# A change to a kernel

A Trainium2 kernel in raw Bass. Each change is traced through the code before it is run; then its result is given, and at the end why.

## The inputs

From the reference program:

~~~python
kernel_name = 'mk_perceiver_d1_seqx_r4_c975f2'
~~~

The reference program's inputs, by name, type and shape:

~~~text
x: float32 [1, 256, 256]
ctx_1024: float32 [1, 4096, 256]
L0_attn_w_attn: float32 [768, 256]
L0_attn_w_proj: float32 [256, 256]
L0_ffn_Wg: float32 [8, 256]
L0_ffn_W1: float32 [8, 512, 256]
L0_ffn_W2: float32 [8, 256, 512]
L0_ffn_W3: float32 [8, 512, 256]
~~~

## The kernel

This version passes the check below. Parts that the changes do not touch are left out, as marked.

~~~python
import math
from contextlib import ExitStack
import concourse.bass as bass
import concourse.mybir as mybir
FP32 = mybir.dt.float32
FP32R = mybir.dt.float32r
ALU = mybir.AluOpType
ACT = mybir.ActivationFunctionType
AX = mybir.AxisListType
P = 128
T, C, S = 256, 256, 4096
TB, KC = T // P, C // P
CH = 512
NCH = S // CH
NT = CH // P
NH, HD = 16, 16
HPT = P // HD
NO = NH // HPT
E, H, CAP = 8, 512, 32
KH = H // P
EG = E // 4
EPS = 1e-5
MASKED = -1e30
TAKEN = -3e38
SLOPES = [2.0 ** (-0.5 * (h + 1)) for h in range(NH)]
WARM_BEFORE_NORM_0 = 9
WARM_BEFORE_NORM_2 = 8
WARM_PER_ROUND = 4
S_TILES = [(i, b) for i in range(NCH - 3) for b in range(TB)] + [(i, b) for b in range(TB) for i in range(NCH - 3, NCH)]
P_TILES = [(0, 0), (1, 0)] + [t for i in range(2, NCH) for t in ((i, 0), (i - 2, 1))] + [(NCH - 2, 1), (NCH - 1, 1)]
S_AT = {t: n for n, t in enumerate(S_TILES)}
P_AT = {t: n for n, t in enumerate(P_TILES)}
SB, PB, KB = 4, 3, 5
POOL_V_LO = 3
NU = 3 * 4
def unit(n):
    rnd, r = divmod(n, 4)
    return (0, [(o, u) for o in range(NO) for u in range(2)], P, r) if rnd == 0 else \
        (1, [(rnd - 1, u) for u in range(2)], 2 * P, r)
ACT_COPIES = (3, 5, 7, 8)
DVE_COPIES = tuple(n for n in range(NU) if n not in ACT_COPIES)
def build(nc, x, ctx_t, ctx_v, w_qkv, w_proj, w_gate, w_up, w_down, out):
    es = ExitStack()
    with es:
        def sem(name):
            return es.enter_context(nc.semaphore(name))
        cursor = [(nc.sbuf_base + 63) // 64 * 64]
        def at(name, shape, offset, dtype=FP32):
            return nc.alloc_sbuf_tensor_at(name, shape, dtype, offset=offset)
        def region(size):
            first = cursor[0]
            cursor[0] += (size * 4 + 63) // 64 * 64
            return first
        def sb(name, shape, dtype=FP32):
            return at(name, shape, region(math.prod(shape[1:])), dtype)
        x_sb = sb("x_sb", [P, TB, C])
        wqkv_sb = sb("wqkv_sb", [P, KC, 3 * C])
        wproj_sb = sb("wproj_sb", [P, NO, C])
        wg_sb = sb("wg_sb", [P, KC, E])
        ident = sb("ident", [P, P])
        power = sb("power", [P, 1])
        headmask = sb("headmask", [P, HPT])
        qmask = sb("qmask", [P, 2])
        onespad = sb("onespad", [P, 3 * HD])
        slot_no = sb("slot_no", [P, CAP])
        stats = sb("stats", [P, TB, 6])
# ... lines 67 to 69 left out
        xn = sb("xn", [P, TB, C])
        xnT = sb("xnT", [P, KC, T])
        chunkneg = sb("chunkneg", [P, TB, NCH])
        negmax = sb("negmax", [P, TB])
# ... lines 74 to 99 left out
        def carve(name, shape, region_at):
            first = region_at[0]
            region_at[0] += (math.prod(shape[1:]) * 4 + 63) // 64 * 64
            return at(name, shape, first)
        k_T = carve("k_T", [P, NO, T], over_v)
# ... lines 105 to 107 left out
        att_T = [att_T0[:, :, :], att_T1[:, 0], att_T1[:, 1]]
# ... lines 109 to 112 left out
        over_bias_end = cursor[0]
        y_T = sb("y_T", [P, NO, T])
        UW = 32 * NH // 2
        vpad = sb("vpad", [P, TB, 2 * (UW + HD)])
        v_slots = [vpad[:, b].rearrange("p (u n) -> p u n", u=2)[:, :, 0:UW].rearrange(
            "p u (m d) -> p u m d", d=32)[:, :, :, 0:HD] for b in range(TB)]
        nmax = sb("nmax", [P, NU, 4])
        r_T = at("r_T", [P, NO, T], split_probs + PB * CH * 4)
        over_v = [over_v_first]
        rel = sb("rel", [P, 3 * P])
# ... lines 123 to 142 left out
        banks = [es.enter_context(nc.psum_tensor(f"bank{i}", [P, 512], FP32)) for i in range(8)]
        s_bank, t_bank, o_bank = banks[0:4], [banks[4], banks[5], banks[0]], banks[6:8]
        ln_ps = [banks[i][:, 0:C].rearrange("p (k t) -> p k t", k=KC) for i in (2, 7)]
        k_ps, q_ps = ([banks[i][:, 0:C].rearrange("p (m t) -> p m t", m=2) for i in pair] for pair in ((1, 4), (0, 5)))
        v_ps = [banks[i][:, 0:C] for i in (4, 7)]
        as_bank, at_bank = banks[0:4], banks[6:8]
        y_bank = [[banks[4], banks[5]], [banks[5], banks[4]]]
        proj_ps = [banks[4][:, C:2 * C], banks[3][:, 0:C]]
        router_ps = [banks[i][0:E, 0:T] for i in (0, 3)]
        place_ps = [banks[1][:, 0:TB * E], banks[4][:, 0:TB * E]]
        xg_ps = [banks[3][:, 0:E * CAP], banks[2][:, 0:E * CAP]]
        scatter_ps = banks[0][:, :].rearrange("p (g b t) -> p g b t", g=EG, b=TB)
        up_ps = [[banks[4], banks[5]], [banks[6], banks[7]]]
        hT_ps = [banks[1], banks[0]]
        down_ps = [banks[2][:, 0:C], banks[3][:, 0:C]]
        moe_ps = [banks[4][:, 0:C], banks[5][:, 0:C]]
        x_loaded = sem("x_loaded")
        k_loaded = [sem(f"k_loaded{j}") for j in range(KB)]
# ... lines 161 to 169 left out
        power_ready = sem("power_ready")
        consts_ready = sem("consts_ready")
        qmask_ready = sem("qmask_ready")
        dve_step = sem("dve_step")
# ... lines 174 to 176 left out
        xnT_in_psum = sem("xnT_in_psum")
        xnT_ready = sem("xnT_ready")
        q_hi_ready = sem("q_hi_ready")
        q_lo_ready = sem("q_lo_ready")
# ... lines 181 to 188 left out
        negmax_ready = sem("negmax_ready")
        probs_ready = sem("probs_ready")
        probsT_in_psum = sem("probsT_in_psum")
        p_hi_ready = sem("p_hi_ready")
        p_lo_ready = sem("p_lo_ready")
        values_ready = sem("values_ready")
        qkv_in_psum = sem("qkv_in_psum")
        q_ready = [sem(f"q_ready{b}") for b in range(TB)]
        k_ready = sem("k_ready")
        vpad_ready = sem("vpad_ready")
        rel_step = sem("rel_step")
        rel_ready = sem("rel_ready")
        bias_ready = sem("bias_ready")
        vzero_ready = sem("vzero_ready")
        ascores_ready = sem("ascores_ready")
        biased_ready = sem("biased_ready")
        aprobs_ready = sem("aprobs_ready")
        aprobsT_in_psum = sem("aprobsT_in_psum")
        copied_act = sem("copied_act")
        copied_dve = sem("copied_dve")
        y_in_psum = sem("y_in_psum")
        y_T_ready = sem("y_T_ready")
        proj_ready = sem("proj_ready")
        x_added = sem("x_added")
        router_in_psum = sem("router_in_psum")
        taken_zeroed = sem("taken_zeroed")
        top_ready = sem("top_ready")
# ... lines 216 to 242 left out
        def wait_copied(eng, n):
            if n in ACT_COPIES:
                eng.wait_ge(copied_act, ACT_COPIES.index(n) + 1)
            else:
                eng.wait_ge(copied_dve, DVE_COPIES.index(n) + 1)
        block = es.enter_context(nc.Block())
        @block.sync
        def _(sync):
# ... lines 251 to 257 left out
            for i in range(NCH - KB, NCH):
                sync.dma_start(v_in[:, i], ctx_v[i]).then_inc(v_loaded[i], 16)
            sync.dma_start(wqkv_sb[:, :, :], w_qkv).then_inc(wqkv_loaded, 16)
            sync.dma_start(wproj_sb[:, :, :], w_proj).then_inc(wproj_loaded, 16)
            sync.dma_start(wg_sb[:, :, :], w_gate).then_inc(wg_loaded, 16)
# ... lines 263 to 274 left out
        def _(pool):
# ... lines 276 to 280 left out
            def rstd_of(n, b):
                pool.wait_ge(vareps_ready, TB * n + b + 1)
                nc.gpsimd.tensor_tensor(rstd[:, b:b + 1], vareps[:, b:b + 1], power[:, :],
                                        ALU.pow).then_inc(rstd_ready, 1)
# ... lines 285 to 296 left out
            nc.gpsimd.memset(taken[:, 0:1], 0.0).then_inc(taken_zeroed, 1)
            nc.gpsimd.memset(headmask[:, :], HD ** -0.5).then_inc(const_step, 1)
            nc.gpsimd.iota(slot_no[:, :], pattern=[[2, CAP]], base=2, channel_multiplier=0,
                           allow_small_or_imprecise_dtypes=True).then_inc(consts_ready, 1)
            pool.wait_ge(const_step, 2)
            nc.gpsimd.affine_select(out=headmask[:, :], in_=headmask[:, :], compare_op=ALU.is_ge, fill=0.0, base=0,
                                    pattern=[[-HD, HPT]], channel_multiplier=1).then_inc(const_step, 1)
            pool.wait_ge(const_step, 3)
            nc.gpsimd.affine_select(out=headmask[:, :], in_=headmask[:, :], compare_op=ALU.is_ge, fill=0.0,
                                    base=HD - 1, pattern=[[HD, HPT]],
                                    channel_multiplier=-1).then_inc(consts_ready, 1)
            nc.gpsimd.memset(vpad[:, :, :], 0.0).then_inc(vzero_ready, 1)
            nc.gpsimd.memset(onespad[:, :], 0.0).then_inc(const_step, 1)
            pool.wait_ge(const_step, 4)
            nc.gpsimd.memset(onespad[:, HD:2 * HD], 1.0).then_inc(consts_ready, 1)
            nc.gpsimd.memset(v_hi[:, :, :, C:C + 1].bitcast(FP32), 1.0).then_inc(v_ones_ready, 1)
            nc.gpsimd.memset(v_hi[:, :, :, C + 1:C + 2].bitcast(FP32), 0.0).then_inc(v_ones_ready, 1)
            def bias_heads(first, end):
                for h in range(first, end):
                    nc.gpsimd.tensor_scalar(bias[:, h], rel[:, :], SLOPES[h], None, ALU.mult).then_inc(bias_ready, 1)
            def split_v_hi(i):
                pool.wait_ge(v_loaded[i], 16)
                nc.gpsimd.tensor_copy(v_hi[:, i, :, 0:C], v_in[:, i]).then_inc(v_hi_ready, 1)
            def split_v_lo(i):
                pool.wait_ge(v_hi_ready, i + 1)
                for n in range(NT):
                    last = nc.gpsimd.tensor_tensor(v_lo[:, i, n], v_in[:, i, n], v_hi[:, i, n, 0:C].bitcast(FP32),
                                                   ALU.subtract)
                last.then_inc(v_lo_ready, 1)
# ... lines 326 to 349 left out
        def _(dve):
            steps = [0]
            def step(ins):
                steps[0] += 1
                ins.then_inc(dve_step, 1)
                dve.wait_ge(dve_step, steps[0])
            def norm_stats(b):
                step(nc.vector.bn_stats(stats[:, b], x_sb[:, b]))
                step(nc.vector.bn_aggr(meanvar[:, b], stats[:, b]))
                nc.vector.tensor_scalar(vareps[:, b:b + 1], meanvar[:, b, 1:2], EPS, None,
                                        ALU.add).then_inc(vareps_ready, 1)
            def norm_apply(n, b):
                dve.wait_ge(rstd_ready, TB * n + b + 1)
                nc.vector.tensor_scalar(xn[:, b], x_sb[:, b], meanvar[:, b, 0:1], rstd[:, b:b + 1], ALU.subtract,
                                        ALU.mult).then_inc(xn_ready, 1)
# ... lines 365 to 378 left out
            def split_k_lo(i):
                dve.wait_ge(k_hi_ready, i + 1)
                nc.vector.tensor_tensor(k_lo[i % KB][:, :, :], k_in[i % KB][:, :, :],
                                        k_hi[i % KB][:, :, :].bitcast(FP32),
                                        ALU.subtract).then_inc(k_lo_ready, 2)
            def split_v_lo(i):
                dve.wait_ge(v_lo_ready, i)
                dve.wait_ge(v_hi_ready, i + 1)
                nc.vector.tensor_tensor(v_lo[:, i], v_in[:, i], v_hi[:, i, :, 0:C].bitcast(FP32),
                                        ALU.subtract).then_inc(v_lo_ready, 1)
            def chunk_max(i, b):
                n = S_AT[i, b]
                dve.wait_ge(scores_kept_s, n + 1)
                nc.vector.tensor_reduce(chunkneg[:, b, i:i + 1], scores_sb[:, b, i], AX.X, ALU.max,
                                        negate=True).then_inc(chunkmax_ready, 1)
            def row_max(b):
                dve.wait_ge(chunkmax_ready, S_AT[NCH - 1, b] + 1)
                nc.vector.tensor_reduce(negmax[:, b:b + 1], chunkneg[:, b], AX.X, ALU.min).then_inc(negmax_ready, 1)
            def lo_of(i, b):
                h = P_AT[i, b]
                dve.wait_ge(p_hi_ready, h + 1)
                nc.vector.tensor_tensor(p_lo[:, h % PB].rearrange("p n q -> p (n q)"), t_bank[h % PB][:, :],
                                        p_hi[:, h % PB].rearrange("p n q -> p (n q)").bitcast(FP32),
                                        ALU.subtract).then_inc(p_lo_ready, 1)
            def add_attention(b):
                dve.wait_ge(values_ready, P_AT[NCH - 1, b] + 1)
                step(nc.vector.reciprocal(rdenom[:, b:b + 1], o_bank[b][:, C:C + 1]))
                step(nc.vector.scalar_tensor_tensor(x_sb[:, b], o_bank[b][:, 0:C], rdenom[:, b:b + 1], x_sb[:, b],
                                                    ALU.mult, ALU.add))
# ... lines 408 to 429 left out
            lo_of(*P_TILES[TB * NCH - 3])
            dve.wait_ge(consts_ready, 3)
            nc.vector.tensor_reduce(qmask[:, :], headmask[:, :].rearrange("p (r u) -> p u r", u=2), AX.X,
                                    ALU.add).then_inc(qmask_ready, 1)
            lo_of(*P_TILES[TB * NCH - 2])
            add_attention(0)
            norm_stats(0)
            lo_of(*P_TILES[TB * NCH - 1])
            norm_apply(1, 0)
            add_attention(1)
            norm_stats(1)
            norm_apply(1, 1)
            def bias_unit(n):
                b, heads, keys, r = unit(n)
                dve.wait_ge(ascores_ready, n // 4 + 1)
                dve.wait_ge(bias_ready, NH)
                if n >= 4:
                    dve.wait_ge(aprobsT_in_psum, n - 3)
                at = (1 - b) * 2 * P
                for m, (o, u) in enumerate(heads):
                    last = nc.vector.tensor_tensor_reduce(
                        out=att[:, n % 4, m * keys:(m + 1) * keys], in0=as_bank[r][:, m * keys:(m + 1) * keys],
                        in1=bias[:, HPT * o + 2 * r + u, at:at + keys], scale=-1.0, scalar=-MASKED, op0=ALU.add,
                        op1=ALU.min, accum_out=nmax[:, n, m:m + 1])
                last.then_inc(biased_ready, 1)
            def copy_transposed(n):
                dve.wait_ge(aprobsT_in_psum, n + 1)
                nc.vector.tensor_copy(att_T[n // 4][:, n % 4], at_bank[n % 2][:, :]).then_inc(copied_dve, 1)
            def normalize_y(o, b):
                cols = slice(b * P, (b + 1) * P)
                dve.wait_ge(y_in_psum, TB * b + o + 1)
                step(nc.vector.reciprocal(r_T[:, o, cols], y_bank[b][o][:, P:2 * P]))
                nc.vector.tensor_tensor(y_T[:, o, cols], y_bank[b][o][:, 0:P], r_T[:, o, cols],
                                        ALU.mult).then_inc(y_T_ready, 1)
            def add_projected(b):
                dve.wait_ge(proj_ready, b + 1)
                nc.vector.tensor_tensor(x_sb[:, b], proj_ps[b], x_sb[:, b], ALU.add).then_inc(x_added, 1)
                dve.wait_ge(x_added, b + 1)
                norm_stats(b)
            for n in range(4):
                bias_unit(n)
            dve.wait_ge(qkv_in_psum, 5)
            dve.wait_ge(qmask_ready, 1)
            nc.vector.tensor_scalar(q_m[:, 0, :, P:2 * P], q_ps[1], qmask[:, 0:1], None, ALU.mult)
            nc.vector.tensor_scalar(q_m[:, 1, :, P:2 * P], q_ps[1], qmask[:, 1:2], None, ALU.mult).then_inc(q_ready[1], 1)
            copy_transposed(0)
            bias_unit(4)
            copy_transposed(1)
            bias_unit(5)
            copy_transposed(2)
            bias_unit(6)
            bias_unit(7)
            copy_transposed(4)
            normalize_y(0, 0)
            normalize_y(1, 0)
            bias_unit(8)
            bias_unit(9)
            copy_transposed(6)
            bias_unit(10)
            bias_unit(11)
            add_projected(0)
            copy_transposed(9)
            normalize_y(0, 1)
            copy_transposed(10)
            norm_apply(2, 0)
            copy_transposed(11)
            normalize_y(1, 1)
            add_projected(1)
            norm_apply(2, 1)
            dve.wait_ge(router_in_psum, 1)
            for r in range(CAP // 8):
                best = top[:, 8 * r:8 * r + 8]
                left = router_ps[0] if r == 0 else work[:, :]
                nc.vector.max(best, left).then_inc(top_ready, 1)
                dve.wait_ge(top_ready, r + 1)
# ... lines 505 to 507 left out
            dve.wait_ge(taken_zeroed, 1)
            step(nc.vector.tensor_scalar(taken[:, 1:], work[:, :], TAKEN / 2, None, ALU.is_le))
            nc.vector.tensor_tensor_scan(place[:, 0], taken[:, 0:T], taken[:, 1:], 1.0, ALU.add,
                                         ALU.add).then_inc(place_ready, 1)
# ... lines 512 to 520 left out
            dve.wait_ge(wsum_ready, 1)
            step(nc.vector.reciprocal(wsum[:, :], wsum[:, :]))
            nc.vector.tensor_scalar(place[:, 1], expd[:, :], wsum[:, :], None, ALU.mult).then_inc(weight_ready, 1)
            dve.wait_ge(place_in_psum, 2)
# ... lines 525 to 538 left out
        def _(scalar):
            def norm_T(n, b):
                scalar.wait_ge(xnT_in_psum, TB * n + b + 1)
                nc.scalar.activation(xnT[:, :, b * P:(b + 1) * P], ln_ps[b], ACT.Copy).then_inc(xnT_ready, 1)
            def split_k_hi(i):
                scalar.wait_ge(k_loaded[i % KB], 16 * (i // KB + 1))
                nc.scalar.activation(k_hi[i % KB][:, :, :], k_in[i % KB][:, :, :], ACT.Copy).then_inc(k_hi_ready, 1)
            def keep_scores(i, b):
                n = S_AT[i, b]
                scalar.wait_ge(scores_in_psum, n + 1)
                nc.scalar.activation(scores_sb[:, b, i], s_bank[n % SB][:, :], ACT.Copy).then_inc(scores_kept_s, 1)
            def exps(i, b):
                scalar.wait_ge(negmax_ready, b + 1)
                scalar.wait_ge(scores_kept_s, S_AT[i, b] + 1)
                nc.scalar.activation(scores_sb[:, b, i], scores_sb[:, b, i], ACT.Exp,
                                     bias=negmax[:, b:b + 1]).then_inc(probs_ready, 1)
            def hi_of(i, b):
                h = P_AT[i, b]
                scalar.wait_ge(probsT_in_psum, h + 1)
                nc.scalar.activation(p_hi[:, h % PB].rearrange("p n q -> p (n q)"), t_bank[h % PB][:, :],
                                     ACT.Copy).then_inc(p_hi_ready, 1)
            split_k_hi(0)
            for b in range(TB):
                scalar.wait_ge(xnT_in_psum, b + 1)
                nc.scalar.activation(q_hi[:, :, b * P:(b + 1) * P], ln_ps[b], ACT.Copy).then_inc(q_hi_ready, 1)
            split_k_hi(1)
            for i in range(NCH - 3):
                keep_scores(i, 0)
                split_k_hi(i + 2 if i < NCH - 4 else NCH - 1)
                keep_scores(i, 1)
                if i == NCH - 5:
# ... lines 570 to 581 left out
            for h in range(2, TB * NCH):
                hi_of(*P_TILES[h])
                if h + 2 < TB * NCH:
                    exps(*P_TILES[h + 2])
            norm_T(1, 0)
            def copy_v(b):
                scalar.wait_ge(qkv_in_psum, 3 * b + 3)
                nc.scalar.activation(v_slots[b], v_ps[b].rearrange("p (u m d) -> p u m d", u=2, d=HD),
                                     ACT.Copy).then_inc(vpad_ready, 1)
            def copy_k(b):
                scalar.wait_ge(qkv_in_psum, 3 * b + 1)
                nc.scalar.activation(k_T[:, :, b * P:(b + 1) * P], k_ps[b], ACT.Copy).then_inc(k_ready, 1)
            def exp_unit(n):
                b, heads, keys, r = unit(n)
                scalar.wait_ge(biased_ready, n + 1)
                for m in range(len(heads)):
                    here = att[:, n % 4, m * keys:(m + 1) * keys]
                    last = nc.scalar.activation(here, here, ACT.Exp, bias=nmax[:, n, m:m + 1], scale=-1.0)
                last.then_inc(aprobs_ready, 1)
            def copy_transposed(n):
                scalar.wait_ge(aprobsT_in_psum, n + 1)
                nc.scalar.activation(att_T[n // 4][:, n % 4], at_bank[n % 2][:, :], ACT.Copy).then_inc(copied_act, 1)
            copy_k(0)
            scalar.wait_ge(qkv_in_psum, 2)
            scalar.wait_ge(qmask_ready, 1)
            nc.scalar.activation(q_m[:, 0, :, 0:P], q_ps[0], ACT.Copy, scale=qmask[:, 0:1])
            nc.scalar.activation(q_m[:, 1, :, 0:P], q_ps[0], ACT.Copy, scale=qmask[:, 1:2]).then_inc(q_ready[0], 1)
            scalar.wait_ge(vzero_ready, 1)
            copy_v(0)
            norm_T(1, 1)
            exp_unit(0)
            copy_k(1)
            exp_unit(1)
            copy_v(1)
            exp_unit(2)
            exp_unit(3)
            exp_unit(4)
            copy_transposed(3)
            exp_unit(5)
            exp_unit(6)
            copy_transposed(5)
            exp_unit(7)
            exp_unit(8)
            copy_transposed(7)
            exp_unit(9)
            copy_transposed(8)
            exp_unit(10)
            exp_unit(11)
            for b in range(TB):
                norm_T(2, b)
            scalar.wait_ge(xn_ready, 3 * TB)
            nc.scalar.activation(xn_hi, xn[:, :, :], ACT.Copy).then_inc(xn_hi_ready, 1)
            scalar.wait_ge(router_in_psum, 2)
            scalar.wait_ge(negtop_ready, 1)
            nc.scalar.activation(expd[:, :], router_ps[1], ACT.Exp, bias=negtop[:, :]).then_inc(expd_ready, 1)
            scalar.wait_ge(xg_in_psum, 1)
            nc.scalar.activation(xg_T[:, 0], xg_ps[0], ACT.Copy).then_inc(xg0_ready, 1)
            def silu(g):
                scalar.wait_ge(gate_in_psum, g + 1)
                nc.scalar.activation(act[:, g], up_ps[g][0][:, :], ACT.Silu).then_inc(silu_ready, 1)
            def copy_hidden(g):
                scalar.wait_ge(hT_in_psum, g + 1)
                nc.scalar.activation(h_T[:, g].rearrange("p k n -> p (k n)"), hT_ps[g][:, :],
                                     ACT.Copy).then_inc(hT_ready, 1)
            silu(0)
            silu(1)
            copy_hidden(0)
            scalar.wait_ge(scatter_in_psum, 1)
            nc.scalar.activation(scatter[:, :, :, :], scatter_ps, ACT.Copy).then_inc(scatter_ready, 1)
            copy_hidden(1)
        @block.tensor
        def _(pe):
            def norm_T(n, b):
                pe.wait_ge(xn_ready, TB * n + b + 1)
                for k in range(KC):
                    last = nc.tensor.transpose(ln_ps[b][:, k], xn[:, b, k * P:(k + 1) * P], ident[:, :])
                last.then_inc(xnT_in_psum, 1)
            def keep_warm(bank, times):
                for _ in range(times):
                    nc.tensor.matmul(bank[:, 0:P], ident[:, :], ident[:, :], start=True, stop=True)
            pe.wait_ge(ident_ready, 1)
            keep_warm(banks[7], WARM_BEFORE_NORM_0)
            norm_T(0, 0)
            norm_T(0, 1)
            def scores_of(i, b):
                n = S_AT[i, b]
# ... lines 668 to 684 left out
            def transpose_of(i, b):
                h = P_AT[i, b]
                pe.wait_ge(probs_ready, h + 1)
                if h >= PB:
                    pe.wait_ge(p_lo_ready, h - PB + 1)
                for n in range(NT):
                    last = nc.tensor.transpose(t_bank[h % PB][:, n * P:(n + 1) * P],
                                               scores_sb[:, b, i, n * P:(n + 1) * P], ident[:, :])
                last.then_inc(probsT_in_psum, 1)
            def values_of(i, b):
                h = P_AT[i, b]
                pe.wait_ge(p_lo_ready, h + 1)
                pe.wait_ge(v_lo_ready, i + 1)
                hi, lo = o_bank[b][:, 0:C + 2], o_bank[b][:, 0:C]
                for n in range(NT):
                    nc.tensor.matmul(hi, p_hi[:, h % PB, n], v_hi[:, i, n], start=(i == 0 and n == 0), stop=False)
                    nc.tensor.matmul(lo, p_hi[:, h % PB, n], v_lo[:, i, n], start=False, stop=False)
                    last = nc.tensor.matmul(hi, p_lo[:, h % PB, n], v_hi[:, i, n], start=False,
                                            stop=(i == NCH - 1 and n == NT - 1))
                last.then_inc(values_ready, 1)
            for i, b in S_TILES[:-1]:
# ... lines 706 to 710 left out
            for h in range(TB * NCH):
# ... lines 712 to 716 left out
                if h == 2:
                    transpose_of(*P_TILES[4])
                if 2 <= h and h + 3 < TB * NCH:
                    transpose_of(*P_TILES[h + 3])
                if h == TB * NCH - 2:
                    norm_T(1, 0)
            pe.wait_ge(wqkv_loaded, 16)
            pe.wait_ge(p_lo_ready, TB * NCH)
            def scores_round(rnd):
                b = min(rnd, 1)
                pe.wait_ge(k_ready, b + 1)
                pe.wait_ge(q_ready[b], 1)
                if rnd:
                    pe.wait_ge(biased_ready, 4 * rnd)
                _, heads, keys, _ = unit(4 * rnd)
                for m, (o, u) in enumerate(heads):
                    for r in range(4):
                        rows = slice(32 * r, 32 * r + 32)
                        last = nc.tensor.matmul(as_bank[r][:, m * keys:(m + 1) * keys],
                                                q_m[rows, u, o, b * P:(b + 1) * P], k_T[rows, o, 0:keys],
                                                start=True, stop=True)
                last.then_inc(ascores_ready, 1)
            def values(b):
                for k in range(KC):
                    last = nc.tensor.matmul(v_ps[b], xnT[:, k, b * P:(b + 1) * P], wqkv_sb[:, k, 2 * C:3 * C],
                                            start=(k == 0), stop=(k == KC - 1))
                last.then_inc(qkv_in_psum, 1)
            def keys_and_queries(b):
                pe.wait_ge(xnT_ready, b + 1)
                cols = slice(b * P, (b + 1) * P)
                for which, ps in ((1, k_ps), (0, q_ps)):
                    if b and which:
                        pe.wait_ge(vpad_ready, 1)
                    for m in range(2):
                        for k in range(KC):
                            at = which * C + m * P
                            last = nc.tensor.matmul(ps[b][:, m], wqkv_sb[:, k, at:at + P], xnT[:, k, cols],
                                                    start=(k == 0), stop=(k == KC - 1))
                    last.then_inc(qkv_in_psum, 1)
            def transpose_unit(n):
                pe.wait_ge(aprobs_ready, n + 1)
                if n == 1:
                    pe.wait_ge(vpad_ready, 2)
                if n >= 2:
                    wait_copied(pe, n - 2)
                for m in range(4):
                    last = nc.tensor.transpose(at_bank[n % 2][:, m * P:(m + 1) * P], att[:, n % 4, m * P:(m + 1) * P],
                                               ident[:, :])
                last.then_inc(aprobsT_in_psum, 1)
            def values_of_heads(o, b):
                at_T = att_T[b * (1 + o)]
                steps = [(k, u) for k in range(b + 1) for u in range(2)]
                def probs_of(j, u, k):
                    m = 2 * (j % 2) + k if b else 2 * o + j % 2
                    return at_T[:, 2 * u + j // 2, m * P:(m + 1) * P]
                for part in range(2):
                    for k, u in steps:
                        for j in range(4):
                            first = u * UW + 32 * (4 * o + j)
                            weights = onespad[:, HD - u * HD:HD - u * HD + 32] if part else vpad[:, k, first:first + 32]
                            last = nc.tensor.matmul(y_bank[b][o][32 * j:32 * j + 32, part * P:(part + 1) * P], weights,
                                                    probs_of(j, u, k),
                                                    start=((k, u) == steps[0]), stop=((k, u) == steps[-1]))
                last.then_inc(y_in_psum, 1)
            def project(b):
                for o in range(NO):
                    pe.wait_ge(y_T_ready, TB * b + o + 1)
                    last = nc.tensor.matmul(proj_ps[b], y_T[:, o, b * P:(b + 1) * P], wproj_sb[:, o],
                                            start=(o == 0), stop=(o == NO - 1))
                last.then_inc(proj_ready, 1)
            keys_and_queries(0)
            values(0)
            scores_round(0)
            norm_T(1, 1)
            keys_and_queries(1)
            transpose_unit(0)
            values(1)
            scores_round(1)
            for n in range(1, 5):
                transpose_unit(n)
            pe.wait_ge(consts_ready, 3)
            for n in range(4):
                wait_copied(pe, n)
            for o in range(NO):
                values_of_heads(o, 0)
            transpose_unit(5)
            scores_round(2)
            transpose_unit(6)
            transpose_unit(7)
            pe.wait_ge(wproj_loaded, 16)
            project(0)
            transpose_unit(8)
            for n in range(4, 8):
                wait_copied(pe, n)
            values_of_heads(0, 1)
            for n in range(9, NU):
                transpose_unit(n)
            for n in range(8, NU):
                wait_copied(pe, n)
            pe.wait_ge(x_added, 1)
            values_of_heads(1, 1)
            norm_T(2, 0)
            project(1)
            def route(copy, b):
                for k in range(KC):
                    last = nc.tensor.matmul(router_ps[copy][:, b * P:(b + 1) * P], wg_sb[:, k],
                                            xnT[:, k, b * P:(b + 1) * P], start=(k == 0), stop=(k == KC - 1))
                if b == TB - 1:
                    last.then_inc(router_in_psum, 1)
            pe.wait_ge(wg_loaded, 16)
            pe.wait_ge(xnT_ready, TB + 1)
            route(0, 0)
            keep_warm(banks[6], WARM_BEFORE_NORM_2)
            norm_T(2, 1)
            pe.wait_ge(xnT_ready, TB + 2)
            route(0, 1)
            for b in range(TB):
                route(1, b)
            def place_T(a):
                for b in range(TB):
                    last = nc.tensor.transpose(place_ps[a][:, b * E:(b + 1) * E], place[:, a, b * P:(b + 1) * P],
                                               ident[0:E, 0:E])
                last.then_inc(place_in_psum, 1)
            for r in range(CAP // 8):
                keep_warm(banks[6], WARM_PER_ROUND)
                pe.wait_ge(round_ready, r + 1)
            keep_warm(banks[6], WARM_PER_ROUND)
            pe.wait_ge(place_ready, 1)
            place_T(0)
            pe.wait_ge(xn_lo_ready, 1)
            for b in range(TB):
                pe.wait_ge(onehot_ready, b + 1)
                for k in range(KC):
                    for part in (xn_hi, xn_lo):
                        last = nc.tensor.matmul(xg_ps[k], part[:, b, k * P:(k + 1) * P], onehot[:, b],
                                                start=(b == 0 and part is xn_hi),
                                                stop=(b == TB - 1 and part is xn_lo))
                    if b == TB - 1:
                        last.then_inc(xg_in_psum, 1)
# ... lines 856 to 860 left out
            def up(g, w, ready):
                for k in range(KC):
                    for j in range(4):
                        e = 4 * g + j
                        last = nc.tensor.matmul(up_ps[g][w][32 * j:32 * j + 32, :], xg_T[:, k, e * CAP:(e + 1) * CAP],
                                                wup_of[g][:, j, w, k], start=(k == 0), stop=(k == KC - 1))
                last.then_inc(ready, 1)
            def hidden_T(g):
                pe.wait_ge(act_ready, g + 1)
                for k in range(KH):
                    last = nc.tensor.transpose(hT_ps[g][:, k * P:(k + 1) * P], act[:, g, k * P:(k + 1) * P],
                                               ident[:, :])
                last.then_inc(hT_in_psum, 1)
            def down(g):
                pe.wait_ge(hT_ready, g + 1)
                for k in range(KH):
                    for j in range(4):
                        last = nc.tensor.matmul(down_ps[g][32 * j:32 * j + 32, :], h_T[:, g, k, 32 * j:32 * j + 32],
                                                wdn_sb[:, 4 * g + j, k], start=(k == 0), stop=(k == KH - 1))
                last.then_inc(down_in_psum, 1)
            def back_to_tokens(g):
                pe.wait_ge(y_e_ready, g + 1)
                for b in range(TB):
                    last = nc.tensor.matmul(moe_ps[b], scatter[:, g, b], y_e[:, g], start=(g == 0),
                                            stop=(g == EG - 1))
                    if g == EG - 1:
                        last.then_inc(moe_in_psum, 1)
# ... lines 888 to 907 left out
def kernel(x, ctx_1024, L0_attn_w_attn, L0_attn_w_proj, L0_ffn_Wg, L0_ffn_W1, L0_ffn_W2, L0_ffn_W3):
# ... lines 909 to 911 left out
    def rows(a, n):
        return a.reshape(n, P, -1).transpose(1, 0, 2)
# ... lines 914 to 931 left out
    aps = [nc.dram_tensor(k, a.shape, mybir.dt.from_np(a.dtype), kind="ExternalInput").ap()
           for k, a in arrays.items()]
    aps.append(nc.dram_tensor("x_out_dram", (P, TB, C), FP32, kind="ExternalOutput").ap())
# ... lines 935 to 938 left out
~~~

## The check

Each version is built for the chip and then run in the instruction-level simulator with its race detector on. The run must end, and the outputs must be finite and agree with the reference within bounds. A version can fail by a data race, a semaphore race, a deadlock, NaN or inf, wrong values, a read of memory that it has not written, or a refusal by the build. The simulator fills memory that was never written with NaN and refuses most reads of bytes that still belong to an earlier tile. The race detector takes semaphore waits and drains, with what follows from them, as order. Queue order serves between TensorE's matmuls and transposes, except in the row-tile case below; on another engine it does not order a compute instruction's write after an earlier compute instruction's read, whatever the distance. It also counts as data races, when nothing orders them, two engines on one PSUM bank and 32-partition quadrant, reads included; two matmuls from different row tiles of one tiling mode into one bank and quadrant; and two Pool instructions in which different Q7 cores both read or both write the same 16 partitions, the cores being counted from each operand's start partition. A wait on an engine's compute instruction covers its earlier compute instructions. Most reads of SBUF or PSUM bytes last written under another tensor's name are refused, padding included.

## Change 1, to the kernel above

~~~diff
--- before.py
+++ after.py
@@ -25,7 +25,7 @@
 SLOPES = [2.0 ** (-0.5 * (h + 1)) for h in range(NH)]
 WARM_BEFORE_NORM_0 = 9
 WARM_BEFORE_NORM_2 = 8
-WARM_PER_ROUND = 4
+WARM_PER_ROUND = 3
 S_TILES = [(i, b) for i in range(NCH - 3) for b in range(TB)] + [(i, b) for b in range(TB) for i in range(NCH - 3, NCH)]
 P_TILES = [(0, 0), (1, 0)] + [t for i in range(2, NCH) for t in ((i, 0), (i - 2, 1))] + [(NCH - 2, 1), (NCH - 1, 1)]
 S_AT = {t: n for n, t in enumerate(S_TILES)}
@@ -37,7 +37,7 @@
     rnd, r = divmod(n, 4)
     return (0, [(o, u) for o in range(NO) for u in range(2)], P, r) if rnd == 0 else \
         (1, [(rnd - 1, u) for u in range(2)], 2 * P, r)
-ACT_COPIES = (3, 5, 7, 8)
+ACT_COPIES = (2, 3, 5, 7, 8, 10, 11)
 DVE_COPIES = tuple(n for n in range(NU) if n not in ACT_COPIES)
 def build(nc, x, ctx_t, ctx_v, w_qkv, w_proj, w_gate, w_up, w_down, out):
     es = ExitStack()
@@ -146,8 +146,9 @@
         k_ps, q_ps = ([banks[i][:, 0:C].rearrange("p (m t) -> p m t", m=2) for i in pair] for pair in ((1, 4), (0, 5)))
         v_ps = [banks[i][:, 0:C] for i in (4, 7)]
         as_bank, at_bank = banks[0:4], banks[6:8]
-        y_bank = [[banks[4], banks[5]], [banks[5], banks[4]]]
-        proj_ps = [banks[4][:, C:2 * C], banks[3][:, 0:C]]
+        y_ps = [[banks[4][:, 0:P], banks[5][:, 0:P]], [banks[4][:, 0:P], banks[3][:, 0:P]]]
+        sum_ps = [[banks[4][:, P:2 * P], banks[5][:, P:2 * P]], [banks[4][:, P:2 * P], banks[2][:, 0:P]]]
+        proj_ps = [banks[b][:, 0:C] for b in range(TB)]
         router_ps = [banks[i][0:E, 0:T] for i in (0, 3)]
         place_ps = [banks[1][:, 0:TB * E], banks[4][:, 0:TB * E]]
         xg_ps = [banks[3][:, 0:E * CAP], banks[2][:, 0:E * CAP]]
@@ -192,9 +193,11 @@
         p_hi_ready = sem("p_hi_ready")
         p_lo_ready = sem("p_lo_ready")
         values_ready = sem("values_ready")
-        qkv_in_psum = sem("qkv_in_psum")
+        q_in_psum = sem("q_in_psum")
+        k_in_psum = sem("k_in_psum")
+        v_in_psum = sem("v_in_psum")
         q_ready = [sem(f"q_ready{b}") for b in range(TB)]
-        k_ready = sem("k_ready")
+        k_ready = [sem(f"k_ready{b}") for b in range(TB)]
         vpad_ready = sem("vpad_ready")
         rel_step = sem("rel_step")
         rel_ready = sem("rel_ready")
@@ -206,6 +209,8 @@
         aprobsT_in_psum = sem("aprobsT_in_psum")
         copied_act = sem("copied_act")
         copied_dve = sem("copied_dve")
+        sums_in_psum = sem("sums_in_psum")
+        r_T_ready = sem("r_T_ready")
         y_in_psum = sem("y_in_psum")
         y_T_ready = sem("y_T_ready")
         proj_ready = sem("proj_ready")
@@ -455,46 +460,56 @@
             def copy_transposed(n):
                 dve.wait_ge(aprobsT_in_psum, n + 1)
                 nc.vector.tensor_copy(att_T[n // 4][:, n % 4], at_bank[n % 2][:, :]).then_inc(copied_dve, 1)
+            def invert_sums(o, b):
+                if (o, b) == (NO - 1, TB - 1):
+                    dve.wait_ge(sums_in_psum, 1)
+                else:
+                    dve.wait_ge(y_in_psum, TB * b + o + 1)
+                nc.vector.reciprocal(r_T[:, o, b * P:(b + 1) * P], sum_ps[b][o]).then_inc(r_T_ready, 1)
             def normalize_y(o, b):
                 cols = slice(b * P, (b + 1) * P)
                 dve.wait_ge(y_in_psum, TB * b + o + 1)
-                step(nc.vector.reciprocal(r_T[:, o, cols], y_bank[b][o][:, P:2 * P]))
-                nc.vector.tensor_tensor(y_T[:, o, cols], y_bank[b][o][:, 0:P], r_T[:, o, cols],
+                dve.wait_ge(r_T_ready, TB * b + o + 1)
+                nc.vector.tensor_tensor(y_T[:, o, cols], y_ps[b][o], r_T[:, o, cols],
                                         ALU.mult).then_inc(y_T_ready, 1)
+            def norm_stats_of(b):
+                dve.wait_ge(x_added, b + 1)
+                norm_stats(b)
             def add_projected(b):
                 dve.wait_ge(proj_ready, b + 1)
                 nc.vector.tensor_tensor(x_sb[:, b], proj_ps[b], x_sb[:, b], ALU.add).then_inc(x_added, 1)
-                dve.wait_ge(x_added, b + 1)
-                norm_stats(b)
             for n in range(4):
                 bias_unit(n)
-            dve.wait_ge(qkv_in_psum, 5)
+            dve.wait_ge(q_in_psum, 2)
             dve.wait_ge(qmask_ready, 1)
             nc.vector.tensor_scalar(q_m[:, 0, :, P:2 * P], q_ps[1], qmask[:, 0:1], None, ALU.mult)
             nc.vector.tensor_scalar(q_m[:, 1, :, P:2 * P], q_ps[1], qmask[:, 1:2], None, ALU.mult).then_inc(q_ready[1], 1)
+            dve.wait_ge(k_in_psum, 2)
+            nc.vector.tensor_copy(k_T[:, :, P:2 * P], k_ps[1]).then_inc(k_ready[1], 1)
             copy_transposed(0)
-            bias_unit(4)
             copy_transposed(1)
-            bias_unit(5)
-            copy_transposed(2)
-            bias_unit(6)
-            bias_unit(7)
+            for n in range(4, 8):
+                bias_unit(n)
+            invert_sums(0, 0)
             copy_transposed(4)
             normalize_y(0, 0)
-            normalize_y(1, 0)
             bias_unit(8)
             bias_unit(9)
             copy_transposed(6)
             bias_unit(10)
             bias_unit(11)
+            invert_sums(1, 0)
+            copy_transposed(9)
+            normalize_y(1, 0)
+            invert_sums(0, 1)
             add_projected(0)
-            copy_transposed(9)
             normalize_y(0, 1)
-            copy_transposed(10)
+            invert_sums(1, 1)
+            normalize_y(1, 1)
+            norm_stats_of(0)
+            add_projected(1)
+            norm_stats_of(1)
             norm_apply(2, 0)
-            copy_transposed(11)
-            normalize_y(1, 1)
-            add_projected(1)
             norm_apply(2, 1)
             dve.wait_ge(router_in_psum, 1)
             for r in range(CAP // 8):
@@ -585,12 +600,9 @@
                     exps(*P_TILES[h + 2])
             norm_T(1, 0)
             def copy_v(b):
-                scalar.wait_ge(qkv_in_psum, 3 * b + 3)
+                scalar.wait_ge(v_in_psum, b + 1)
                 nc.scalar.activation(v_slots[b], v_ps[b].rearrange("p (u m d) -> p u m d", u=2, d=HD),
                                      ACT.Copy).then_inc(vpad_ready, 1)
-            def copy_k(b):
-                scalar.wait_ge(qkv_in_psum, 3 * b + 1)
-                nc.scalar.activation(k_T[:, :, b * P:(b + 1) * P], k_ps[b], ACT.Copy).then_inc(k_ready, 1)
             def exp_unit(n):
                 b, heads, keys, r = unit(n)
                 scalar.wait_ge(biased_ready, n + 1)
@@ -601,8 +613,9 @@
             def copy_transposed(n):
                 scalar.wait_ge(aprobsT_in_psum, n + 1)
                 nc.scalar.activation(att_T[n // 4][:, n % 4], at_bank[n % 2][:, :], ACT.Copy).then_inc(copied_act, 1)
-            copy_k(0)
-            scalar.wait_ge(qkv_in_psum, 2)
+            scalar.wait_ge(k_in_psum, 1)
+            nc.scalar.activation(k_T[:, :, 0:P], k_ps[0], ACT.Copy).then_inc(k_ready[0], 1)
+            scalar.wait_ge(q_in_psum, 1)
             scalar.wait_ge(qmask_ready, 1)
             nc.scalar.activation(q_m[:, 0, :, 0:P], q_ps[0], ACT.Copy, scale=qmask[:, 0:1])
             nc.scalar.activation(q_m[:, 1, :, 0:P], q_ps[0], ACT.Copy, scale=qmask[:, 1:2]).then_inc(q_ready[0], 1)
@@ -610,23 +623,23 @@
             copy_v(0)
             norm_T(1, 1)
             exp_unit(0)
-            copy_k(1)
+            copy_v(1)
             exp_unit(1)
-            copy_v(1)
             exp_unit(2)
             exp_unit(3)
-            exp_unit(4)
+            copy_transposed(2)
             copy_transposed(3)
-            exp_unit(5)
-            exp_unit(6)
+            for n in range(4, 8):
+                exp_unit(n)
             copy_transposed(5)
-            exp_unit(7)
             exp_unit(8)
             copy_transposed(7)
             exp_unit(9)
+            exp_unit(10)
             copy_transposed(8)
-            exp_unit(10)
             exp_unit(11)
+            copy_transposed(10)
+            copy_transposed(11)
             for b in range(TB):
                 norm_T(2, b)
             scalar.wait_ge(xn_ready, 3 * TB)
@@ -724,7 +737,7 @@
             pe.wait_ge(p_lo_ready, TB * NCH)
             def scores_round(rnd):
                 b = min(rnd, 1)
-                pe.wait_ge(k_ready, b + 1)
+                pe.wait_ge(k_ready[b], 1)
                 pe.wait_ge(q_ready[b], 1)
                 if rnd:
                     pe.wait_ge(biased_ready, 4 * rnd)
@@ -737,22 +750,27 @@
                                                 start=True, stop=True)
                 last.then_inc(ascores_ready, 1)
             def values(b):
+                pe.wait_ge(xnT_ready, b + 1)
                 for k in range(KC):
                     last = nc.tensor.matmul(v_ps[b], xnT[:, k, b * P:(b + 1) * P], wqkv_sb[:, k, 2 * C:3 * C],
                                             start=(k == 0), stop=(k == KC - 1))
-                last.then_inc(qkv_in_psum, 1)
-            def keys_and_queries(b):
+                last.then_inc(v_in_psum, 1)
+            def queries(b):
                 pe.wait_ge(xnT_ready, b + 1)
-                cols = slice(b * P, (b + 1) * P)
-                for which, ps in ((1, k_ps), (0, q_ps)):
-                    if b and which:
-                        pe.wait_ge(vpad_ready, 1)
-                    for m in range(2):
-                        for k in range(KC):
-                            at = which * C + m * P
-                            last = nc.tensor.matmul(ps[b][:, m], wqkv_sb[:, k, at:at + P], xnT[:, k, cols],
-                                                    start=(k == 0), stop=(k == KC - 1))
-                    last.then_inc(qkv_in_psum, 1)
+                for m in range(2):
+                    for k in range(KC):
+                        last = nc.tensor.matmul(q_ps[b][:, m], wqkv_sb[:, k, m * P:(m + 1) * P],
+                                                xnT[:, k, b * P:(b + 1) * P], start=(k == 0), stop=(k == KC - 1))
+                last.then_inc(q_in_psum, 1)
+            def keys(b):
+                pe.wait_ge(xnT_ready, b + 1)
+                if b:
+                    pe.wait_ge(vpad_ready, 1)
+                for m in range(2):
+                    for k in range(KC):
+                        last = nc.tensor.matmul(k_ps[b][:, m], wqkv_sb[:, k, C + m * P:C + (m + 1) * P],
+                                                xnT[:, k, b * P:(b + 1) * P], start=(k == 0), stop=(k == KC - 1))
+                last.then_inc(k_in_psum, 1)
             def transpose_unit(n):
                 pe.wait_ge(aprobs_ready, n + 1)
                 if n == 1:
@@ -763,60 +781,66 @@
                     last = nc.tensor.transpose(at_bank[n % 2][:, m * P:(m + 1) * P], att[:, n % 4, m * P:(m + 1) * P],
                                                ident[:, :])
                 last.then_inc(aprobsT_in_psum, 1)
+            def over_heads(o, b, out, weights_of):
+                at_T = att_T[b * (1 + o)]
+                for u in range(2):
+                    for r in (2 * u, 2 * u + 1):
+                        wait_copied(pe, 4 * b * (1 + o) + r)
+                    for k in range(b + 1):
+                        for j in range(4):
+                            m = 2 * (j % 2) + k if b else 2 * o + j % 2
+                            last = nc.tensor.matmul(out[32 * j:32 * j + 32], weights_of(k, u, j),
+                                                    at_T[:, 2 * u + j // 2, m * P:(m + 1) * P],
+                                                    start=(u == 0 and k == 0), stop=(u == 1 and k == b))
+                return last
             def values_of_heads(o, b):
-                at_T = att_T[b * (1 + o)]
-                steps = [(k, u) for k in range(b + 1) for u in range(2)]
-                def probs_of(j, u, k):
-                    m = 2 * (j % 2) + k if b else 2 * o + j % 2
-                    return at_T[:, 2 * u + j // 2, m * P:(m + 1) * P]
-                for part in range(2):
-                    for k, u in steps:
-                        for j in range(4):
-                            first = u * UW + 32 * (4 * o + j)
-                            weights = onespad[:, HD - u * HD:HD - u * HD + 32] if part else vpad[:, k, first:first + 32]
-                            last = nc.tensor.matmul(y_bank[b][o][32 * j:32 * j + 32, part * P:(part + 1) * P], weights,
-                                                    probs_of(j, u, k),
-                                                    start=((k, u) == steps[0]), stop=((k, u) == steps[-1]))
-                last.then_inc(y_in_psum, 1)
+                pe.wait_ge(vpad_ready, b + 1)
+                last = over_heads(o, b, sum_ps[b][o], lambda k, u, j: onespad[:, HD - u * HD:HD - u * HD + 32])
+                if (o, b) == (NO - 1, TB - 1):
+                    last.then_inc(sums_in_psum, 1)
+                def values_at(k, u, j):
+                    first = u * UW + 32 * (4 * o + j)
+                    return vpad[:, k, first:first + 32]
+                over_heads(o, b, y_ps[b][o], values_at).then_inc(y_in_psum, 1)
             def project(b):
+                pe.wait_ge(biased_ready, 4 * 2 + b + 1)
                 for o in range(NO):
                     pe.wait_ge(y_T_ready, TB * b + o + 1)
                     last = nc.tensor.matmul(proj_ps[b], y_T[:, o, b * P:(b + 1) * P], wproj_sb[:, o],
                                             start=(o == 0), stop=(o == NO - 1))
                 last.then_inc(proj_ready, 1)
-            keys_and_queries(0)
+            keys(0)
+            queries(0)
             values(0)
             scores_round(0)
             norm_T(1, 1)
-            keys_and_queries(1)
+            values(1)
+            queries(1)
             transpose_unit(0)
-            values(1)
+            keys(1)
+            transpose_unit(1)
             scores_round(1)
-            for n in range(1, 5):
+            transpose_unit(2)
+            transpose_unit(3)
+            pe.wait_ge(consts_ready, 3)
+            values_of_heads(0, 0)
+            transpose_unit(4)
+            scores_round(2)
+            transpose_unit(5)
+            values_of_heads(1, 0)
+            for n in range(6, 9):
                 transpose_unit(n)
-            pe.wait_ge(consts_ready, 3)
-            for n in range(4):
-                wait_copied(pe, n)
-            for o in range(NO):
-                values_of_heads(o, 0)
-            transpose_unit(5)
-            scores_round(2)
-            transpose_unit(6)
-            transpose_unit(7)
+            pe.wait_ge(y_T_ready, 1)
+            values_of_heads(0, 1)
+            transpose_unit(9)
+            transpose_unit(10)
             pe.wait_ge(wproj_loaded, 16)
             project(0)
-            transpose_unit(8)
-            for n in range(4, 8):
-                wait_copied(pe, n)
-            values_of_heads(0, 1)
-            for n in range(9, NU):
-                transpose_unit(n)
-            for n in range(8, NU):
-                wait_copied(pe, n)
-            pe.wait_ge(x_added, 1)
+            transpose_unit(11)
+            pe.wait_ge(biased_ready, NU)
             values_of_heads(1, 1)
+            project(1)
             norm_T(2, 0)
-            project(1)
             def route(copy, b):
                 for k in range(KC):
                     last = nc.tensor.matmul(router_ps[copy][:, b * P:(b + 1) * P], wg_sb[:, k],
@@ -840,7 +864,6 @@
             for r in range(CAP // 8):
                 keep_warm(banks[6], WARM_PER_ROUND)
                 pe.wait_ge(round_ready, r + 1)
-            keep_warm(banks[6], WARM_PER_ROUND)
             pe.wait_ge(place_ready, 1)
             place_T(0)
             pe.wait_ge(xn_lo_ready, 1)
~~~

### Trace

1. Hunks in order.
- `WARM_PER_ROUND` goes from 4 to 3 (bank 6).
- `ACT_COPIES` = (2,3,5,7,8,10,11), so `DVE_COPIES` = (0,1,4,6,9).
- PSUM: y/sum of (o,b) = (0,0) and (0,1) in bank 4, (1,0) in bank 5, (1,1) with y in bank 3 and sums in bank 2. `proj_ps` moves to banks 0 and 1.
- `qkv_in_psum` splits into q, k and v; `k_ready` is per block; `sums_in_psum` and `r_T_ready` are new.
- DVE: `invert_sums`, `norm_stats_of`, the k copy of block 1, a new order.
- ACT: `copy_k(0)` inlined, a new order.
- PE: `queries`, `keys`, `over_heads`, a `biased_ready` wait in `project`, a new order, one `keep_warm` dropped.
- Partly left out: `kernel`, `scores_of`, and the offsets of `att`, `att_T`, `q_m`; nothing is assumed of them.

2. Deadlock, first half. Notation: T = transpose_unit, E = exp_unit, B = bias_unit, C = copy_transposed, S = scores_round, V = values_of_heads.
- PE runs keys0, queries0, values0, S0. ACT's k copy and q copies feed S0, and S0 frees B0–B3.
- ACT runs copy_v(0), norm_T(1,1), E0. PE runs values1, queries1, T0, keys1 (`vpad_ready` 1 is met).
- ACT runs copy_v(1), E1. T1 needs `aprobs_ready` 2 and `vpad_ready` 2, both met.
- DVE runs q_m, the k copy (`k_in_psum` 2), C0, C1. S1 has `k_ready[1]`, `q_ready[1]`, `biased_ready` 4.
- T2 needs C0 and T3 needs C1. ACT runs C2, C3. V(0,0) needs C0–C3.
- B4–B7 need S1 and T1–T4. T4 follows V(0,0) and needs E4, which needs B4, and C2. B7 needs T4.
- S2 needs `biased_ready` 8, which B7 gives. No cycle so far.

3. Deadlock, second half.
- T5 needs E5 and C3. V(1,0) needs C0–C3.
- DVE runs invert(0,0), C4, normalize(0,0), B8 (S2, T5), B9 (T6).
- T6 needs E6 and C4. T7 needs E7 and C5, and ACT's C5 needs T5.
- DVE's C6 needs T6, B10 needs T7, B11 needs T8. T8 needs E8 and C6; E8 stands after C5 and needs B8.
- ACT runs C7, E9, E10, C8, E11. V(0,1) needs C4–C7. T9 needs E9 and C7, T10 needs E10 and C8.
- DVE runs invert(1,0), C9, normalize(1,0). `project(0)` needs `y_T_ready` 2. T11 needs E11 and C9. ACT runs C10, C11.
- V(1,1) needs C8–C11. DVE's invert(0,1), add_projected(0) and normalize(0,1) depend only on PE work before V(1,1). `project(1)` needs `y_T_ready` 3 and 4.
- `norm_T(2,0)` needs `xn_ready` 5 from `norm_apply(2,0)`, which follows add_projected(1) and so project(1). The chain ends.

4. Counts. Copy order on ACT is 2,3,5,7,8,10,11 and on DVE 0,1,4,6,9, matching the tuples. `y_in_psum`, `r_T_ready` and `y_T_ready` rise in the order (0,0),(1,0),(0,1),(1,1), matching `TB*b+o+1`. Each has one incrementing engine. `vareps_ready` and `rstd_ready` keep the order 0, 1, and `meanvar`, `rstd` are indexed by b.

5. Bank 7: ln_ps[1], v_ps[1], at_bank[1]. `values(1)` waits `xnT_ready` 2, ACT's read of ln_ps[1]. T1 waits `vpad_ready` 2, ACT's read of v_ps[1]. PE's `norm_T(1,1)` waits `xn_ready` 4, after `add_attention(1)` read o_bank[1]. Ordered.

6. Bank 4: v_ps[0], k_ps[1], y.
- `keys(1)` waits `vpad_ready` 1.
- Does V(0,0) overwrite k_ps[1] under DVE's copy? S1 waited `k_ready[1]` and precedes it.
- V(0,1) follows `pe.wait_ge(y_T_ready, 1)`, which covers invert(0,0) and normalize(0,0).
- invert(0,0) and invert(0,1) wait `y_in_psum`, the last matmul into the bank, so PE is done there.

7. Bank 5: q_ps[1] is read by DVE before `q_ready[1]`, which S1 waits for ahead of V(1,0). `queries(1)` follows the kept `p_lo_ready` wait. invert(1,0) waits `y_in_psum` 2.

8. Banks 2 and 3 (as_bank, then V(1,1)). `pe.wait_ge(biased_ready, NU)` covers B10 and B11. invert(1,1) reads bank 2 after `sums_in_psum` while PE writes bank 3, a different bank. `norm_T(2,0)` writes bank 2 after `xn_ready` 5, later on DVE than invert(1,1). `route(1,b)` writes bank 3 later still.

9. Banks 0 and 1. S0 waits `k_ready[0]` and `q_ready[0]` before it overwrites k_ps[0] and q_ps[0]. `project(0)` waits `biased_ready` 9 (B8 reads bank 0) and `project(1)` waits 10 (B9 reads bank 1). `route(0,0)` into bank 0 and `place_T(0)` into bank 1 follow the `xn_ready` 5 wait, which covers both adds.

10. Row tiles. S writes bank r from row tile r. Do full-row matmuls meet a row-tiled one in a bank? `project` and V(1,1) reach S2 through `biased_ready` and `ascores_ready`. PE's `norm_T(1,1)` is a transpose, in ln_ps[1], and ln_ps[1] is bank 7, outside banks 0–3. S0's bank 2 held ln_ps[0], read by ACT before `k_ready[0]`.

11. Accumulation flags. In bank 4, sums run u=0 (start) and u=1 for each quadrant j, and only then y starts. The Trainium skill, "PSUM — Partial Sum Buffer", says a first matmul clears the bits of bank × quadrant but not the data. The finished sums survive, and no two groups are open in one quadrant. For b=1, start is (u=0,k=0) and stop (u=1,k=1). The order of k and u is swapped, and the same terms are summed with the same `m` and row index `2*u + j//2`.

12. at_bank: Tn waits C(n−2), and Cn waits Tn. Bank 6's last reader is C10 on ACT; V(1,1) waits for it before `keep_warm(banks[6])`. Bank 7's last reader is C11, before `norm_T(2,1)`.

13. SBUF. `att[:, n%4]`: Bn waits T(n−4), which itself waited E(n−4). In `over_heads`, step u reads rows 2u and 2u+1 after `wait_copied` of `4b(1+o)+r`: units 0–3, 4–7, 8–11, matching `att_T[n//4]`. `k_T[:, :, P:2P]` is written by DVE while S0 reads only columns 0:P; S1 reads both halves after both `k_ready` waits. `r_T` is read after `r_T_ready`. `x_sb` is read after `x_added`.

14. Aliased regions. `k_T` is carved over the v region. DVE's write follows `k_in_psum` 2, incremented by a PE matmul queued after all `values_of`, so their reads are covered. `r_T` starts at `split_probs + PB * CH * 4`, and its first write follows V(0,0), likewise later. C2 now writes att_T0 from ACT after T2. C4 follows T4 and V(0,0) but may precede V(1,0); it writes `att_T[1]`, a view of att_T1, and V(1,0) reads att_T0. The offsets of the two are left out, so no finding rests on them. normalize(1,0) now follows B11, and it writes `y_T`, allocated on its own by `sb`.

15. DVE neighbours. `norm_stats_of(1)` follows `norm_stats_of(0)` with separate b slices. The `reciprocal` and `tensor_copy` each take one PSUM input and write fp32 to SBUF. `norm_apply(2,0)` reads `meanvar[:,0]` through `rstd_ready`, and overwrites `xn` after PE work that followed its transposes. ACT's `norm_T(2,b)` overwrites `xnT` after `xnT_in_psum`, past all q, k and v reads.

16. No printed line gives a race, a cycle or a wrong sum. The riskiest new access is V(1,1) writing banks 2 and 3 after the last bias reads, closed by `pe.wait_ge(biased_ready, NU)`; next is bank 4's reuse, closed by `pe.wait_ge(y_T_ready, 1)`. The remaining doubt is the unprinted SBUF overlay. The version should pass.

Verdict before the run: it passes the check (chance of passing: 82 in 100).

### Result

The version passed the check. It also gave the right result on a Trainium2 chip.

## Why change 1 passed

A near version failed with a data race:

~~~text
PsumBankConflict: PSUM bank conflict (core 0): DVE READ(bank4) and the earlier PE WRITE(bank4) both use PSUM bank 4, partitions 0-31, and nothing orders them: the earlier instruction is PE instruction #446 and engine DVE is only synchronized with PE instructions through #441.
Prior Instruction I-1411 :  PE Matmult wait:S[copied_act]>=1 out=[dt.float32@bank4_set:[[512, 32], [1, 128]]] in=[dt.float32@att_T0_76_set+1024:[[2048, 128], [1, 128]], dt.float32@vpad_101_set+256:[[1088, 128], [1, 32]]] start_tensor_calc=False stop_tensor_calc=True tile_size=(128, 32) tile_position=(0, 0) 
[cut]
~~~

From that version to this one (the hunks that bear on the fault; 10 others are left out):

~~~diff
--- before.py
+++ after.py
@@ -147,6 +147,6 @@
         v_ps = [banks[i][:, 0:C] for i in (4, 7)]
         as_bank, at_bank = banks[0:4], banks[6:8]
-        y_ps, sum_ps = ([[banks[4 + b][:, o * C + first:o * C + first + P] for o in range(NO)] for b in range(TB)]
-                        for first in (0, P))
+        y_ps = [[banks[4][:, 0:P], banks[5][:, 0:P]], [banks[4][:, 0:P], banks[3][:, 0:P]]]
+        sum_ps = [[banks[4][:, P:2 * P], banks[5][:, P:2 * P]], [banks[4][:, P:2 * P], banks[2][:, 0:P]]]
         proj_ps = [banks[b][:, 0:C] for b in range(TB)]
         router_ps = [banks[i][0:E, 0:T] for i in (0, 3)]
@@ -462,5 +462,8 @@
                 nc.vector.tensor_copy(att_T[n // 4][:, n % 4], at_bank[n % 2][:, :]).then_inc(copied_dve, 1)
             def invert_sums(o, b):
-                dve.wait_ge(sums_in_psum, TB * b + o + 1)
+                if (o, b) == (NO - 1, TB - 1):
+                    dve.wait_ge(sums_in_psum, 1)
+                else:
+                    dve.wait_ge(y_in_psum, TB * b + o + 1)
                 nc.vector.reciprocal(r_T[:, o, b * P:(b + 1) * P], sum_ps[b][o]).then_inc(r_T_ready, 1)
             def normalize_y(o, b):
@@ -806,6 +810,6 @@
                                             start=(o == 0), stop=(o == NO - 1))
                 last.then_inc(proj_ready, 1)
+            keys(0)
             queries(0)
-            keys(0)
             values(0)
             scores_round(0)
~~~

The delicate place is DVE reading softmax sums from a PSUM bank that PE may still be writing. The rule is in the check's description and in the Trainium skill, "PSUM — Partial Sum Buffer": two engines on one bank and 32-partition quadrant collide even at disjoint columns, so guards go by bank.

In the near version `sum_ps` and `y_ps` of block 0 both lay in `banks[4 + b]`, and `invert_sums` waited only `dve.wait_ge(sums_in_psum, TB * b + o + 1)`. PE went straight on to the value matmuls into bank 4. The message shows that pair: the PE write takes `vpad` weights against `att_T0` with `stop_tensor_calc=True` on partitions 0-31, instruction #446, while DVE is synchronized only through #441. The DVE read is likely the `reciprocal` of `invert_sums(0, 0)`; its text is cut. By that page such a collision also gives wrong reads on the chip (not run).

The passing version waits `y_in_psum`, raised by the last value matmul, wherever sums and values share a bank. It keeps `sums_in_psum` only for (1,1), where sums are in `banks[2]` and values in `banks[3]`. Bank 4 is written again only after `pe.wait_ge(y_T_ready, 1)`. The original kernel's `normalize_y` was protected by the same `y_in_psum` wait.

The trace in hindsight. The forecast was right. Steps 6 to 8 decided it: `invert_sums` waits `y_in_psum` for banks 4 and 5, and for (1,1) reads bank 2 while PE writes bank 3. Steps 2 and 3 miscount one wait: `bias_unit(n)` waits `aprobsT_in_psum` for `n - 3`, which is T(n−4), as step 13 says. So B4–B7 need T0–T3, B7 does not need T4, and B8–B11 need T4–T7. The true waits are weaker than those traced, so the finding of no cycle stands. Step 16 ranked V(1,1) against the bias reads as the riskiest access; the near version broke instead at the sums read that step 6 closed in one line. Step 14 left open what stands in left-out lines: the offsets of `att_T0` and `att_T1` and the extent of the region under `k_T`. The run with the race detector settles that overlay doubt for the check, and the chip run gave the right result.

To carry over. When a reciprocal or copy out of PSUM is moved earlier behind a new semaphore, check whether PE still writes other columns of the same bank and quadrant after that increment. If it does, the read can wait for the increment of the last of those matmuls, PE can wait for the read before it issues them, or the operand can go in a separate bank or quadrant.
